# A change to a kernel

A Trainium2 kernel in raw Bass. Each change is traced through the code before it is run; then its result is given, and at the end why.

## The inputs

From the reference program:

~~~python
kernel_name = 'mk_prb_d2_jaxref_r8_9a049a'
~~~

The reference program's inputs, by name, type and shape:

~~~text
L0_attn_u: float32 [2, 2048, 128]
L0_attn_w_in: float32 [384, 128]
L0_attn_b_in: float32 [384]
L0_attn_conv_w: float32 [384, 3]
L0_attn_conv_b: float32 [384]
L0_attn_w1: float32 [64, 33]
L0_attn_b1: float32 [64]
L0_attn_w2: float32 [256, 64]
L0_attn_b2: float32 [256]
L0_attn_filt_bias: float32 [2, 128]
L0_attn_filt_decay: float32 [2, 128]
L0_attn_w_out: float32 [128, 128]
L0_attn_b_out: float32 [128]
L0_ffn_router_w: float32 [128, 8]
L0_ffn_router_bias: float32 []
L0_ffn_gate_w: float32 [8, 128, 64]
L0_ffn_up_w: float32 [8, 128, 64]
L0_ffn_down_w: float32 [8, 64, 128]
L0_ffn_s_gate_w: float32 [128, 256]
L0_ffn_s_up_w: float32 [128, 256]
L0_ffn_s_down_w: float32 [256, 128]
L1_attn_wq: float32 [128, 128]
L1_attn_bq: float32 [128]
L1_attn_wk: float32 [128, 128]
L1_attn_bk: float32 [128]
L1_attn_wv: float32 [128, 128]
L1_attn_bv: float32 [128]
L1_attn_wo: float32 [128, 128]
L1_attn_bo: float32 [128]
L1_ffn_W_A: float32 [8, 64, 128]
L1_ffn_W_B: float32 [8, 256, 64]
L1_ffn_W_up: float32 [8, 256, 128]
L1_ffn_W_down: float32 [8, 128, 256]
~~~

## The kernel

This version passes the check below. Parts that the changes do not touch are left out, as marked.

~~~python
import math
import numpy as np
import concourse.bass as bass
from concourse import mybir
from contextlib import ExitStack
F32 = mybir.dt.float32
F32R = mybir.dt.float32r
ALU = mybir.AluOpType
ACT = mybir.ActivationFunctionType
AX = mybir.AxisListType
P = 128
B, L, D = 2, 2048, 128
NI = L // P
T = B * NI
TOK = B * L
CH = 512
NCH = TOK // CH
TPC = CH // P
OD = 3 * D
K1 = 2 * NI
NK = K1 // 2 + 1
EMB, FH = 33, 64
# ... lines 23 to 26 left out
M1 = E1 * F1W // P
PAIRS = E1 // 2
EPS = 1e-5
XS_AT, GH_AT, RANK_AT, SUB_AT, EXP_AT, RW_AT, WT_AT = 0, 3, 8, 9, 11, 12, 14
Q_AT, QF_AT, ND_AT, WO_AT, OT_AT, BACK_AT, FIN_AT = 10, 12, 15, 2, 5, 7, 8
LAG = 3
XS0_AT, UP_AT, DN_AT, PREP_AT, COMP_AT = 4, 5, 10, 5, 6
STEPS = NCH + 5
ARENA_WORDS = 53000
ARENA_AT = 16640
Z_AT, SIN_AT = 4, 30
MAGIC = 12582912.0
PI2_HI = 6.28125
PI2_LO = 2 * math.pi - PI2_HI
PI_IN = 3.1415925
def hyena_moe_program(nc, x, w_inT, conv_w, conv_b, b_in, peT, w1T, b1, w2b, fdec, fbias, w_outT, b_out,
# ... lines 43 to 45 left out
    wexp = [nc.dram_tensor(f"expert_weights_{n}", (T, 8, P), F32, kind="Internal").ap() for n in range(2)]
    ctx = ExitStack()
    with ctx:
        words = [0]
        arena = nc.alloc_sbuf_tensor_at("arena", [P, ARENA_WORDS], F32, offset=ARENA_AT)
        def region(n):
            at = words[0]
            words[0] += -(-n // 8) * 8
            assert words[0] <= ARENA_WORDS, words[0]
            return at
        def view(at, *dims, parts=P):
            n = int(np.prod(dims))
            v = arena[0:parts, at:at + n]
            if len(dims) == 1:
                return v
            names = "abcd"[:len(dims)]
            return v.rearrange("p (%s) -> p %s" % (" ".join(names), " ".join(names)),
                               **{c: d for c, d in zip(names, dims)})
        def split_part(name, at, *dims):
            n = int(np.prod(dims))
            names = "abcd"[:len(dims)]
            t = nc.alloc_sbuf_tensor_at(name, [P, n], F32R, offset=ARENA_AT + 4 * at)
            return t[:, :].rearrange("p (%s) -> p %s" % (" ".join(names), " ".join(names)),
                                     **{c: d for c, d in zip(names, dims)})
        def split_view(name, at, *dims):
            return split_part(name + "_hi", at, *dims), split_part(name + "_lo", at + int(np.prod(dims)), *dims)
        IDENT = view(region(P), P)
        DFTB = view(region(K1 * 8), K1 * 8)
        IDFTB = view(region(NI * 4), NI * 4)
        NEGT = view(region(NI), NI)
        BEFORE = view(region(64), 8, 8)
        HEADS = view(region(P), P)
        EDGES = view(region(2), 2)
        ROUTB = view(region(1), 1)
        B1 = view(region(1), 1, parts=FH)
        BQ = view(region(1), 1)
        BO = view(region(1), 1)
        BOUT = view(region(D), D)
        ROUTW = view(region(E0), E0)
        MV = view(region(2 * T), T, 2)
        RSTD = view(region(T), T)
        STAT = view(region(6 * T), T, 6)
        HALF = view(region(16), 2, 8)
        SHIFT = view(region(2 * P), 2, P)
        rX = region(T * D)
        rG = region(T * 2 * D)
        rV = region(T * D)
# ... lines 93 to 97 left out
        X = view(rX, T, D)
        G = view(rG, T, 2, D)
        V = view(rV, T, D)
        VG = view(rV, B * 16, NI, 8)
        H = view(rH, NK, 2, 2 * D)
        A = view(rA, 2 * D // 4, K1, 4)
        XNT = view(rA, TOK + 2)
        XN = view(rY, T, D)
        MF = view(rF, NK, 3, P)
        MI = view(rI, NK, 3, P)
        FT = view(rY, 2, CH)
        ZT = view(rY, 4, CH)
        T1 = view(rY + 1024, 2, 2, 2 * D)
        T2 = view(rY + 2048, 2, 2, 2 * D)
        YS = view(rY + 3072, 2, 2, 2 * D)
        WRES = view(rH + 4096, 3, OD)
        RBIAS = view(rH + 4096 + 3 * OD, 3, OD)
        CWB = view(rH + 4096 + 6 * OD, 3, OD)
        BINB = view(rH + 4096 + 9 * OD, OD)
        CBB = view(rH + 4096 + 10 * OD, OD)
        WIN = view(rH + 3712, OD)
        PET = view(rH, L, parts=EMB)
        SINT = view(rH + L, L, parts=FH + 1)
        SIN64 = view(rH + L, L, parts=FH)
        DEC = view(rH + 2 * L, NI, 2 * D)
        ZF = SIN64
        ZN = view(rH + 2 * L, L, parts=FH)
        HT = view(rY, 2 * D // 8, NI, 8)
# ... lines 126 to 134 left out
        FDB = view(small, 2 * D)
        FBB = view(small + 2 * D, 2 * D)
        W1S = view(small + 4 * D, FH, parts=EMB)
        W2S = view(small + 4 * D + FH, 2 * D, parts=FH + 1)
        WOUT = view(small + 6 * D + FH, D)
        def router_scratch(at):
            return (view(at, T, 8), view(at + 256, T, 8), view(at + 512, T, 8), view(at + 768, T, 8),
                    view(at + 1024, T * 8), view(at + 1024, T, 8), view(at + 1280, 2, P), view(at + 1536, T),
                    view(at + 1536 + T, T))
        LOG, SCO, COR, RNK, WGT, WGT3, WTT, RED, RED2 = router_scratch(rH + L)
        CMP0 = (view(rI, T, 8, 8), view(rI + 2048, T, 8, 8))
        VT = view(rY + 3072, 2, CH)
        assert rY + 4096 == rF
        XNR = view(rY + 2048, 2, TPC, D)
        KVS = view(rH, 3, 2, 2 * P + 1)
        KEX = view(rH + 1544, 3, 2, P)
        KVB = view(rH + 2400, B, P)
        KSB = view(rH + 2656, B, P)
        KSC = view(rH + 2912, B, 1)
        XNT1 = view(rG, TOK)
        XHI, XLO = split_view("x", rG + TOK, 2, CH)
        ACC1 = view(rG + TOK + 4 * CH, 2, CH)
        TMP1 = view(rG + TOK + 6 * CH, 2, CH)
        GWH, GWL = split_view("gate_weights", rH + 3072, M1, P)
# ... lines 159 to 161 left out
        q0 = rA + 6144
        LOG1, SCO1, COR1, RNK1 = (view(q0 + 32 * n, TPC, 8) for n in range(4))
        WGT1, WGT13 = view(q0 + 128, TPC * 8), view(q0 + 128, TPC, 8)
        WTT1 = view(q0 + 160, P, parts=TPC * 8)
        RED11, RED12 = view(q0 + 288, TPC), view(q0 + 292, TPC)
        CMP1 = (view(q0 + 320, TPC, 8, 8), view(q0 + 576, TPC, 8, 8))
        QMN, QEX, QPS, DEN, ATT = (view(rV + CH * n, CH) for n in range(5))
        rW = rF
        WA1 = view(rW, PAIRS, P)
        WAT = view(rW + 512, PAIRS, P)
        WB1 = view(rW + 1024, M1, P)
        UP1 = view(rW + 3072, M1, P)
        DN1 = view(rW + 5120, M1, P)
        UPH, UPL = split_view("up_weights", rW + 7168, M1, P)
        w0 = rW + 7168 + 2 * M1 * P
        WQ = view(w0, P)
        WKV = view(w0 + P, 2 * P)
        WO = view(w0 + 3 * P, P)
        BKV = view(w0 + 4 * P, 2 * P)
        WAH, WAL = split_view("router_weights", w0 + 6 * P, PAIRS, P)
        assert w0 + 14 * P <= rI + NK * 3 * P
        DNH, DNL = split_view("down_weights", rW + 1024, M1, P)
        SG1 = view(rY, 2, CH)
        AM1 = view(rY + 1024, 2, CH)
        AML = split_part("activations_lo", rY + 2048, 4, CH)
        AMH = split_part("activations_hi", rH, 4, CH)
        OT1 = view(rV + 5 * CH, CH)
        ST1 = view(q0 + 832, 2, TPC, D)
        assert q0 + 832 + 2 * CH <= rY
        PS = [ctx.enter_context(nc.psum_tensor(f"bank{n}", [P, CH], F32)) for n in range(8)]
        def bank(n, *dims, at=0):
            n_words = int(np.prod(dims))
            v = PS[n][:, at:at + n_words]
            names = "abcd"[:len(dims)]
            return v if len(dims) == 1 else v.rearrange(
                "p (%s) -> p %s" % (" ".join(names), " ".join(names)), **{c: d for c, d in zip(names, dims)})
        def sem(name):
            return ctx.enter_context(nc.semaphore(name))
# ... lines 200 to 279 left out
        wt1_in = sem("wt1_in")
        st_wexp1 = sem("st_wexp1")
        wb_zero = sem("wb_zero")
        one_set = sem("one_set")
        kv_mm = sem("kv_mm")
        kv_bias = sem("kv_bias")
        k_min = sem("k_min")
        k_exp = sem("k_exp")
        k_fm = sem("k_fm")
        kvs_mm = sem("kvs_mm")
        kv_mask = sem("kv_mask")
        gh_mm = sem("gh_mm")
        sq_in = sem("sq_in")
        comp_mm = sem("comp_mm")
        gw_hi = sem("gw_hi")
        gw_lo = sem("gw_lo")
        up_hi = sem("up_hi")
        up_lo = sem("up_lo")
        dn_hi = sem("dn_hi")
        dn_lo = sem("dn_lo")
# ... lines 300 to 302 left out
        scaled = sem("scaled")
        am_in = sem("am_in")
        am_lo = sem("am_lo")
        x_hi = sem("x_hi")
        x_lo = sem("x_lo")
        q_mm = sem("q_mm")
        q_min = sem("q_min")
        q_relu = sem("q_relu")
        q_exp = sem("q_exp")
        q_fm = sem("q_fm")
        nd_mm = sem("nd_mm")
        att_in = sem("att_in")
        g1_mm = sem("g1_mm")
        u1_mm = sem("u1_mm")
# ... lines 317 to 322 left out
        N_CONST = 12 * 16
# ... lines 324 to 326 left out
        def a_bank(K):
            return PS[F1_BANKS[K % 4]][:, :]
        def a_slot(n):
            return arena[:, rA + CH * n:rA + CH * (n + 1)]
        def a_rows(s, n):
            return A[:, :, s:s + n, :].rearrange("p g s c -> p s g c")
        def h_blocks(j):
            return HT[:, :, 2 * j:2 * j + 2, :].rearrange("p g i c -> p i g c")
        def z_slots(k):
            return (0, 1) if k == 0 else (1, 1) if k == NK - 1 else (2 * k, 2)
        def add_down(dve, ck):
            dve.wait_ge(down_mm, N0 * (ck + 1))
            xs = X[:, TPC * ck:TPC * (ck + 1), :]
            nc.vector.tensor_tensor(out=xs, in0=bank(4 + ck % 2, TPC, D), in1=xs, op=ALU.add).then_inc(x_added, 1)
        outv = out.rearrange("b (i a) c -> a (b i) c", a=P)
        def store(sp, ck):
            sp.wait_ge(y_sum, ck + 1)
            sp.dma_start(outv[:, TPC * ck:TPC * (ck + 1), :], ST1[:, ck % 2]).then_inc(st_out[ck % 2], 16)
        def gate_bank(ck, t):
            return 6 if ck else 3 + t % 2
        def router_bank(ck):
            return 7 if ck else 3
        def gate_square(act, ck, t):
            act.wait_ge(gh_mm, TPC * ck + t + 1)
            if ck and t == 0:
                act.wait_ge(log1_in, TPC * ck)
            nc.scalar.activation(SQ1[:, t, :, :], bank(gate_bank(ck, t), E1, R1), ACT.Square).then_inc(sq_in, 1)
        def split_hi(act, ck):
            if ck >= 2:
                act.wait_ge(u1_mm, M1 * (ck - 1))
            else:
                act.wait_ge(xnt1_in, ck + 1)
            nc.scalar.activation(XHI[:, ck % 2, :], XNT1[:, CH * ck:CH * (ck + 1)], ACT.Copy).then_inc(x_hi, 1)
        def split_lo(pool, ck):
            pool.wait_ge(x_hi, ck + 1)
            nc.gpsimd.tensor_tensor(out=XLO[:, ck % 2, :], in0=XNT1[:, CH * ck:CH * (ck + 1)],
                                    in1=XHI[:, ck % 2, :].bitcast(F32), op=ALU.subtract).then_inc(x_lo, 1)
        def router_root(pool, ck, t):
            pool.wait_ge(log1_in, TPC * ck + t + 1)
            nc.gpsimd.tensor_tensor(out=SCO1[:, t, :], in0=LOG1[:, t, :], in1=HALF[:, 1, :], op=ALU.pow)\
              .then_inc(sqrt1, 1)
        def router_exp(act, ck):
            act.wait_ge(sub1, ck + 1)
            nc.scalar.activation(SCO1, SCO1, ACT.Exp).then_inc(exp1, 1)
        @block.sync
        def _(sp):
            xv = x.rearrange("b (i a) c -> a (b i) c", a=P)
            sp.dma_start(IDENT, ident).then_inc(ld_ident, 16)
            for n in range(4):
                sp.dma_start(X[:, 8 * n:8 * n + 8, :], xv[:, 8 * n:8 * n + 8, :]).then_inc(ld_x[n], 16)
            for dst, src in ((ROUTW, rout_w), (ROUTB, rout_b.partition_broadcast(P)),
                             (BEFORE, before), (EDGES, edges), (BOUT, b_out.partition_broadcast(P)), (DFTB, dft_b),
                             (IDFTB, idft_b), (NEGT, negt), (HEADS, heads), (B1, b1), (BQ, bq),
                             (BO, bo)):
                sp.dma_start(dst, src).then_inc(ld_const, 16)
            for dst, src in ((W1S, w1T), (W2S, w2b), (FDB, fdec.partition_broadcast(P)),
                             (FBB, fbias.partition_broadcast(P)), (WOUT, w_outT)):
                sp.dma_start(dst, src).then_inc(ld_filt, 16)
            sp.dma_start(PET, peT).then_inc(ld_pe, 16)
            sp.wait_ge(lnt_done, NCH)
            for dst, src in ((GW0, gate0), (UW0, up0), (DW0, down0)):
                sp.dma_start(dst, src).then_inc(ld_w0, 16)
            sp.dma_start(MF, dft_f).then_inc(ld_dft, 16)
            sp.wait_ge(rt_out, 2)
            sp.dma_start(wexp[0].rearrange("(n t) e a -> (t e) n a", n=2), WTT).then_inc(st_wexp, 16)
            sp.wait_ge(st_wexp, 16)
            sp.dma_start(MI, dft_i).then_inc(ld_idft, 16)
            for ck in range(NCH):
                for m in range(M0):
                    if ck:
                        sp.wait_ge(weighted, M0 * (ck - 1) + m + 1)
                    for e2 in range(2):
                        src = wexp[0][TPC * ck:TPC * (ck + 1), 2 * m + e2, :]
                        sp.dma_start(WB0[64 * e2:64 * e2 + 64, m, :].rearrange("p (t a) -> p t a", a=P),
                                     src.partition_broadcast(64)).then_inc(ld_wexp0[m], 16)
            sp.wait_ge(i1_mm, 2 * NK)
            sp.wait_ge(wb_zero, 1)
            for e in range(E1):
                h0 = 64 * (e % 2)
                sp.dma_start(WB1[h0:h0 + 64, 2 * e:2 * e + 2, :], w_b[e]).then_inc(ld_w1, 16)
            for dst, src in ((WA1, w_a), (WAT, w_at), (UP1, w_up), (DN1, w_dn), (WQ, wq), (WKV, wkv), (WO, wo),
                             (BKV, bkv.partition_broadcast(P))):
                sp.dma_start(dst, src).then_inc(ld_w1, 16)
            for ck in range(NCH):
                sp.wait_ge(wt1_in, ck + 1)
                sp.dma_start(wexp[1][TPC * ck:TPC * (ck + 1)].rearrange("t e a -> (t e) a"), WTT1)\
                  .then_inc(st_wexp1, 16)
                sp.wait_ge(st_wexp1, 16 * (ck + 1))
                for e in range(E1):
                    if ck:
                        sp.wait_ge(scaled, E1 * (ck - 1) + e + 1)
                    sp.dma_start(WBC1[:, e, :].rearrange("p (t a) -> p t a", a=P),
                                 wexp[1][TPC * ck:TPC * (ck + 1), e, :].partition_broadcast(P))\
                      .then_inc(ld_wexp1[e], 16)
                if ck >= 2:
                    store(sp, ck - 2)
            store(sp, NCH - 2)
            store(sp, NCH - 1)
            sp.wait_ge(st_out[0], 16 * NCH // 2)
            sp.wait_ge(st_out[1], 16 * NCH // 2)
        @block.gpsimd
        def _(pool):
            done = [0]
            def link(ins):
                done[0] += 1
                ins.then_inc(pool_chain, 1)
                pool.wait_ge(pool_chain, done[0])
            for dst, src in ((WIN, w_inT), (CWB, conv_w.rearrange("k o -> (k o)").partition_broadcast(P)
                                            .rearrange("p (k o) -> p k o", k=3)),
                             (BINB, b_in.partition_broadcast(P)), (CBB, conv_b.partition_broadcast(P))):
                pool.dma_start(dst, src).then_inc(ld_res, 16)
            nc.gpsimd.memset(SHIFT[:, :, :], 0.0).then_inc(half_set, 1)
            nc.gpsimd.memset(HALF[:, 0, :], -0.5).then_inc(half_set, 1)
            nc.gpsimd.memset(HALF[:, 1, :], 0.5).then_inc(half_set, 1)
            pool.wait_ge(ld_res, 64)
            for d in range(3):
                link(nc.gpsimd.tensor_tensor(out=WRES[:, d, :], in0=WIN, in1=CWB[:, d, :], op=ALU.mult))
            for n in range(4):
                pool.wait_ge(ln_var, n + 1)
                rs = RSTD[:, 8 * n:8 * n + 8]
                nc.gpsimd.tensor_tensor(out=rs, in0=rs, in1=HALF[:, 0, :], op=ALU.pow).then_inc(ln_rstd, 1)
            pool.wait_ge(ld_const, N_CONST)
            for d in range(3):
                link(nc.gpsimd.tensor_tensor(out=CWB[:, d, :], in0=BINB, in1=CWB[:, d, :], op=ALU.mult))
            link(nc.gpsimd.tensor_tensor(out=RBIAS[:, 0, :], in0=CWB[:, 0, :], in1=CWB[:, 1, :], op=ALU.add))
            link(nc.gpsimd.tensor_tensor(out=RBIAS[:, 0, :], in0=RBIAS[:, 0, :], in1=CWB[:, 2, :], op=ALU.add))
            link(nc.gpsimd.tensor_tensor(out=RBIAS[:, 0, :], in0=RBIAS[:, 0, :], in1=CBB, op=ALU.add))
            for n, d in ((1, 0), (2, 2)):
                link(nc.gpsimd.tensor_scalar(out=CWB[:, d, :], in0=CWB[:, d, :], scalar1=EDGES[:, n - 1:n],
# ... lines 456 to 463 left out
            for ck in range(NCH):
                for m in range(M0):
# ... lines 466 to 468 left out
                    nc.gpsimd.tensor_tensor(out=AM0[:, n % 3, :], in0=AM0[:, n % 3, :], in1=WB0[:, m, :],
                                            op=ALU.mult).then_inc(weighted, 1)
            for j in range(NI // 2):
                pool.wait_ge(h_dec, j + 1)
                hv = h_blocks(j)
                nc.gpsimd.tensor_tensor(out=hv, in0=hv, in1=FBB.rearrange("p (g c) -> p g c", c=8).unsqueeze(1)
                                        .broadcast_to((P, 2, 2 * D // 8, 8)),
                                        op=ALU.add).then_inc(h_ready, 1)
            for c in range(2):
                for k in range(NK):
# ... lines 479 to 485 left out
                    nc.gpsimd.tensor_tensor(out=YS[:, s, 1, :], in0=T1[:, s, 1, :], in1=T2[:, s, 0, :],
                                            op=ALU.add).then_inc(y_in, 1)
            pool.wait_ge(i1_mm, 2 * NK)
            nc.gpsimd.memset(WB1[:, :, :], 0.0).then_inc(wb_zero, 1)
            nc.gpsimd.memset(KVS[:, :, :, 2 * P:2 * P + 1], 1.0).then_inc(one_set, 1)
            for st in range(STEPS):
                if 1 <= st <= NCH:
                    pool.wait_ge(ln1_var, st)
                    rs = RSTD[:, TPC * (st - 1):TPC * st]
                    nc.gpsimd.tensor_tensor(out=rs, in0=rs, in1=HALF[:, 0, 0:TPC], op=ALU.pow).then_inc(ln1_rstd, 1)
                if 5 <= st < NCH + 5:
                    for j in (2 * (st - 5), 2 * (st - 5) + 1):
                        pool.wait_ge(k_exp, j + 1)
                        k = KVS[:, j % 3, :, 0:P]
                        nc.gpsimd.tensor_tensor(out=k, in0=k, in1=KEX[:, j % 3], op=ALU.add).then_inc(k_fm, 1)
                if 4 <= st < NCH + 4:
                    for j in (2 * (st - 4), 2 * (st - 4) + 1):
                        pool.wait_ge(kv_bias, j + 1)
                        if j >= 3:
                            pool.wait_ge(k_fm, j - 2)
                        nc.gpsimd.tensor_scalar(out=KEX[:, j % 3], in0=KVS[:, j % 3, :, 0:P], scalar1=0.0,
                                                scalar2=None, op0=ALU.min).then_inc(k_min, 1)
                if st == PREP_AT + 1:
                    for t in range(TPC):
                        router_root(pool, 0, t)
                if st == XS0_AT:
                    pool.wait_ge(wa_hi, 1)
                    nc.gpsimd.tensor_tensor(out=WAL[:, :, :], in0=WA1, in1=WAH[:, :, :].bitcast(F32),
                                            op=ALU.subtract).then_inc(wa_lo, 1)
                    split_lo(pool, 0)
                for at, whole, hi, lo, hi_in, lo_in in ((UP_AT, UP1, UPH, UPL, up_hi, up_lo),
                                                        (DN_AT, DN1, DNH, DNL, dn_hi, dn_lo)):
                    if st in (at, at + 1):
                        ms = slice(M1 // 2 * (st - at), M1 // 2 * (st - at + 1))
                        pool.wait_ge(hi_in, 1)
                        nc.gpsimd.tensor_tensor(out=lo[:, ms, :], in0=whole[:, ms, :], in1=hi[:, ms, :].bitcast(F32),
                                                op=ALU.subtract).then_inc(lo_in, 1)
            def accumulate(q):
                ck, e = divmod(q, E1)
                if e:
                    pool.wait_ge(scaled, q + 1)
                    acc = ACC1[:, ck % 2, :]
                    if e >= 2:
                        pool.wait_ge(summed, (E1 - 1) * ck + e - 1)
                    nc.gpsimd.tensor_tensor(out=acc, in0=acc, in1=TMP1[:, q % 2, :], op=ALU.add).then_inc(summed, 1)
            for n in range(NCH * M1 + LAG + 3):
                ck, m = divmod(n, M1)
# ... lines 533 to 546 left out
        def _(act):
# ... lines 548 to 551 left out
            act.wait_ge(rt_sub, 1)
            nc.scalar.activation(SCO, SCO, ACT.Exp).then_inc(rt_exp, 1)
            act.wait_ge(ld_filt, 80)
            for n in range(NCH * N0):
# ... lines 556 to 568 left out
            def block_copies(t):
                def ft(j):
                    J = 8 * t + j
                    act.wait_ge(f0_mm, J + 1)
                    if J >= 2:
                        act.wait_ge(f1_mm, 2 * (J - 1))
                    if t and j < 2:
                        act.wait_ge(i3_mm, 16 * (t - 1))
                    nc.scalar.activation(FT[:, J % 2, :], PS[6 + J % 2][:, :], ACT.Copy).then_inc(ft_in, 1)
                def a(j):
                    K = 16 * t + 2 * j + 1
                    act.wait_ge(f1_mm, K + 1)
                    nc.scalar.activation(a_slot(2 * j + 1), a_bank(K), ACT.Copy).then_inc(a_in[1], 1)
# ... lines 582 to 603 left out
            for st in range(STEPS):
# ... lines 605 to 609 left out
                if 3 <= st < NCH + 3:
                    j = st - 3
                    act.wait_ge(xnt1_mm, j + 1)
                    nc.scalar.activation(XNT1[:, CH * j:CH * (j + 1)], PS[0][:, :], ACT.Copy).then_inc(xnt1_in, 1)
                if 4 <= st < NCH + 4:
                    for j in (2 * (st - 4), 2 * (st - 4) + 1):
                        act.wait_ge(k_min, j + 1)
                        k = KVS[:, j % 3, :, 0:P]
                        nc.scalar.activation(k, k, ACT.Relu)
                        nc.scalar.activation(KEX[:, j % 3], KEX[:, j % 3], ACT.Exp).then_inc(k_exp, 1)
                if st == XS0_AT:
                    act.wait_ge(ld_w1, N_W1)
                    nc.scalar.activation(WAH[:, :, :], WA1, ACT.Copy).then_inc(wa_hi, 1)
                    split_hi(act, 0)
                if st == DN_AT:
                    act.wait_ge(comp_mm, PAIRS)
                    act.wait_ge(up_lo, 2)
                    nc.scalar.activation(DNH[:, :, :], DN1[:, :, :], ACT.Copy).then_inc(dn_hi, 1)
                if st == UP_AT:
                    nc.scalar.activation(UPH[:, :, :], UP1[:, :, :], ACT.Copy).then_inc(up_hi, 1)
                if st == PREP_AT:
                    for t in range(TPC):
                        gate_square(act, 0, t)
                if COMP_AT <= st < COMP_AT + PAIRS:
                    q = st - COMP_AT
                    act.wait_ge(comp_mm, q + 1)
                    nc.scalar.activation(GWH[:, 4 * q:4 * q + 4, :], bank(4, 4, P), ACT.Copy).then_inc(gw_hi, 1)
                if st == PREP_AT + 4:
                    router_exp(act, 0)
            for ck in range(NCH):
                for m in range(M1):
                    n = M1 * ck + m
                    act.wait_ge(g1_mm, n + 1)
                    if n >= 2:
# ... lines 644 to 648 left out
                        if GH_AT <= m < GH_AT + TPC:
                            gate_square(act, ck + 1, m - GH_AT)
                        if m == EXP_AT:
                            router_exp(act, ck + 1)
                    if m == Q_AT + 1:
                        act.wait_ge(q_mm, ck + 1)
                        act.wait_ge(q_min, ck + 1)
                        if ck:
                            act.wait_ge(nd_mm, ck)
                        nc.scalar.activation(QPS, PS[6][:, :], ACT.Relu, bias=BQ).then_inc(q_relu, 1)
                        nc.scalar.activation(QEX, QMN, ACT.Exp).then_inc(q_exp, 1)
        @block.vector
        def _(dve):
            done = [0]
            def link(ins):
                done[0] += 1
                ins.then_inc(dve_chain, 1)
                dve.wait_ge(dve_chain, done[0])
            def stats(t0, n):
                for t in range(t0, t0 + n):
                    ins = nc.vector.bn_stats(out=STAT[:, t, :], in_=X[:, t, :])
                link(ins)
                for t in range(t0, t0 + n):
                    ins = nc.vector.bn_aggr(out=MV[:, t, :], in_=STAT[:, t, :])
                link(ins)
                return nc.vector.tensor_scalar(out=RSTD[:, t0:t0 + n], in0=MV[:, t0:t0 + n, 1], scalar1=EPS,
                                               scalar2=None, op0=ALU.add)
            def normed(t, dst):
                return nc.vector.tensor_scalar(out=dst, in0=X[:, t, :], scalar1=MV[:, t, 0:1],
                                               scalar2=RSTD[:, t:t + 1], op0=ALU.subtract, op1=ALU.mult)
            def pairs_of(values, n):
                return (values.unsqueeze(2).broadcast_to((P, n, 8, 8)), values.unsqueeze(3).broadcast_to((P, n, 8, 8)))
            def rank_ties(values, ge, n):
                vj, ve = pairs_of(values, n)
                link(nc.vector.tensor_tensor(out=ge, in0=vj, in1=ve, op=ALU.is_ge))
                link(nc.vector.tensor_tensor(out=ge, in0=ge, in1=BEFORE.unsqueeze(1).broadcast_to((P, n, 8, 8)),
                                             op=ALU.mult))
            def rank_larger(values, ge, gt, n):
                vj, ve = pairs_of(values, n)
                link(nc.vector.tensor_tensor(out=gt, in0=vj, in1=ve, op=ALU.is_gt))
                link(nc.vector.tensor_tensor(out=ge, in0=ge, in1=gt, op=ALU.max))
            def chosen(ge, rnk, k):
                link(nc.vector.tensor_reduce(out=rnk, in_=ge, axis=AX.X, op=ALU.add))
                link(nc.vector.tensor_scalar(out=rnk, in0=rnk, scalar1=float(k), scalar2=None, op0=ALU.is_lt))
            def per_tile(v, n):
                return v.unsqueeze(2).broadcast_to((P, n, 8))
            def normalise(dst, src, red, inv, tiny, n):
                link(nc.vector.tensor_reduce(out=red, in_=src, axis=AX.X, op=ALU.add))
                if tiny:
                    link(nc.vector.tensor_scalar(out=red, in0=red, scalar1=tiny, scalar2=None, op0=ALU.add))
                link(nc.vector.reciprocal(inv, red))
                return nc.vector.tensor_tensor(out=dst, in0=src, in1=per_tile(inv, n), op=ALU.mult)
# ... lines 701 to 807 left out
            def block_copies(t):
                for j in range(8):
                    K = 16 * t + 2 * j
                    dve.wait_ge(f1_mm, K + 1)
                    nc.vector.tensor_copy(a_slot(2 * j), a_bank(K)).then_inc(a_in[0], 1)
# ... lines 813 to 816 left out
            for c in range(2):
# ... lines 818 to 832 left out
                for r in range(8):
                    R = 8 * c + r
# ... lines 835 to 847 left out
            def norm_sum(ck, t):
                dve.wait_ge(sq_in, TPC * ck + t + 1)
                nc.vector.tensor_reduce(out=LOG1[:, t, :], in_=SQ1[:, t, :, :], axis=AX.X, op=ALU.add)\
                  .then_inc(log1_in, 1)
            def router_rank(ck):
                dve.wait_ge(log1_in, TPC * (ck + 1))
                rank_ties(LOG1, CMP1[0], TPC)
                rank_larger(LOG1, *CMP1, TPC)
            def router_sub(ck):
                chosen(CMP1[0], RNK1, 2)
                dve.wait_ge(sqrt1, TPC * (ck + 1))
                link(nc.vector.tensor_reduce(out=RED11, in_=SCO1, axis=AX.X, op=ALU.max))
                nc.vector.tensor_tensor(out=SCO1, in0=SCO1, in1=per_tile(RED11, TPC), op=ALU.subtract)\
                  .then_inc(sub1, 1)
            def router_weights(ck):
                dve.wait_ge(exp1, ck + 1)
                link(nc.vector.tensor_tensor(out=COR1, in0=RNK1, in1=SCO1, op=ALU.mult))
                normalise(WGT13, COR1, RED11, RED12, None, TPC).then_inc(w1_in, 1)
            def weights_out(ck):
                dve.wait_ge(wt1_mm, ck + 1)
                if ck:
                    dve.wait_ge(st_wexp1, 16 * ck)
                nc.vector.tensor_copy(WTT1, PS[router_bank(ck)][0:TPC * 8, 0:P]).then_inc(wt1_in, 1)
            dve.wait_ge(one_set, 1)
            for st in range(1, STEPS):
                if st <= NCH:
                    j = st - 1
                    dve.wait_ge(o_mm, j + 1)
                    xs = X[:, TPC * j:TPC * (j + 1), :]
                    nc.vector.tensor_tensor(out=xs, in0=bank(7, TPC, D), in1=xs, op=ALU.add).then_inc(o_added, 1)
                    dve.wait_ge(o_added, j + 1)
                    stats(TPC * j, TPC).then_inc(ln1_var, 1)
                if 4 <= st < NCH + 4:
                    for j in (2 * (st - 4), 2 * (st - 4) + 1):
# ... lines 882 to 884 left out
                        nc.vector.tensor_tensor(out=KVS[:, j % 3, :, 0:2 * P], in0=bank(1 + j % 2, 2, 2 * P),
                                                in1=BKV.unsqueeze(1).broadcast_to((P, 2, 2 * P)), op=ALU.add)\
                          .then_inc(kv_bias, 1)
                if st <= NCH:
                    j = st - 1
# ... lines 890 to 900 left out
                                            op=ALU.subtract).then_inc(gw_lo, 1)
                if st == PREP_AT + 1:
                    for t in range(TPC):
                        norm_sum(0, t)
                if st == PREP_AT + 2:
                    router_rank(0)
                if st == PREP_AT + 3:
                    router_sub(0)
                if st == PREP_AT + 4:
                    router_weights(0)
                if st == PREP_AT + 6:
                    weights_out(0)
            dve.wait_ge(kvs_mm, T)
            for b in range(B):
                nc.vector.tensor_tensor(out=KVB[:, b, :], in0=PS[5][:, 256 * b:256 * b + P], in1=HEADS, op=ALU.mult)
                link(nc.vector.tensor_copy(KSC[:, b, :], PS[5][:, 256 * b + P:256 * b + P + 1]))
                nc.vector.tensor_scalar(out=KSB[:, b, :], in0=HEADS, scalar1=KSC[:, b, :], scalar2=None,
                                        op0=ALU.mult).then_inc(kv_mask, 1)
            def scale(q):
                ck, e = divmod(q, E1)
                dve.wait_ge(down1_mm, 2 * (q + 1))
                dve.wait_ge(ld_wexp1[e], 16 * (ck + 1))
                if e == 0 and ck >= 2:
                    dve.wait_ge(ot_in, ck - 1)
                if e and q >= 2:
                    dve.wait_ge(summed, (E1 - 1) * ck + max(e - 2, 0))
                nc.vector.tensor_tensor(out=TMP1[:, q % 2, :] if e else ACC1[:, ck % 2, :], in0=PS[4 + q % 2][:, :],
                                        in1=WBC1[:, e, :], op=ALU.mult).then_inc(scaled, 1)
            def total(ck):
                dve.wait_ge(wo_mm, ck + 1)
                dve.wait_ge(summed, (E1 - 1) * (ck + 1))
                if ck:
                    dve.wait_ge(y_mm, ck)
                nc.vector.scalar_tensor_tensor(out=OT1, in0=PS[7][:, :], scalar=BO, in1=ACC1[:, ck % 2, :],
                                               op0=ALU.add, op1=ALU.add).then_inc(ot_in, 1)
            def finish(ck):
                dve.wait_ge(y_mm, ck + 1)
                if ck >= 2:
                    dve.wait_ge(st_out[ck % 2], 16 * (ck // 2))
                nc.vector.tensor_tensor(out=ST1[:, ck % 2], in0=bank(7, TPC, D),
                                        in1=X[:, TPC * ck:TPC * (ck + 1), :], op=ALU.add).then_inc(y_sum, 1)
            for n in range(NCH * M1 + LAG + 2):
                ck, m = divmod(n, M1)
                if ck < NCH:
# ... lines 945 to 952 left out
                    nc.vector.tensor_tensor(out=AMH[:, n % 4, :], in0=PS[2 + n % 2][:, :], in1=SG1[:, n % 2, :],
                                            op=ALU.mult).then_inc(mult1, 1)
                if n >= LAG + 2 and (n - LAG - 2) % 2 == 0:
                    scale((n - LAG - 2) // 2)
# ... lines 957 to 966 left out
                        router_sub(ck + 1)
                    if m == RW_AT:
                        router_weights(ck + 1)
                    if m == WT_AT:
                        weights_out(ck + 1)
                if ck < NCH:
                    if m == Q_AT:
                        dve.wait_ge(q_mm, ck + 1)
                        nc.vector.tensor_scalar(out=QMN, in0=PS[6][:, :], scalar1=BQ, scalar2=0.0,
                                                op0=ALU.add, op1=ALU.min).then_inc(q_min, 1)
                    if m == QF_AT:
                        dve.wait_ge(q_exp, ck + 1)
                        nc.vector.tensor_tensor(out=QPS, in0=QPS, in1=QEX, op=ALU.add).then_inc(q_fm, 1)
                    if m == ND_AT:
                        dve.wait_ge(nd_mm, ck + 1)
                        link(nc.vector.tensor_scalar(out=DEN, in0=PS[7][:, :], scalar1=1e-6, scalar2=None,
                                                     op0=ALU.add))
                        for h in range(2):
                            hs = slice(CH // 2 * h, CH // 2 * (h + 1))
                            ins = nc.vector.reciprocal(DEN[:, hs], DEN[:, hs])
                        link(ins)
                        if ck:
                            dve.wait_ge(wo_mm, ck)
                        nc.vector.tensor_tensor(out=ATT, in0=PS[6][:, :], in1=DEN, op=ALU.mult).then_inc(att_in, 1)
            total(NCH - 1)
            finish(NCH - 1)
        @block.tensor
        def _(pe):
# ... lines 995 to 1029 left out
            def down0_step(n):
                ck, m = divmod(n, N0)
                if m < M0:
                    pe.wait_ge(weighted, M0 * ck + m + 1)
                else:
                    pe.wait_ge(mult_done, n + 1)
                if m == 0 and ck >= 2:
                    pe.wait_ge(x_added, ck - 1)
                for t in range(TPC):
                    ins = mm(PS[4 + ck % 2][:, D * t:D * (t + 1)], AM0[:, n % 3, P * t:P * (t + 1)],
                             DW0[:, m, :], start=(m == 0 and t == 0), stop=(m == N0 - 1), skip_group_check=True)
                ins.then_inc(down_mm, 1)
# ... lines 1042 to 1076 left out
            def block_dft(t, src):
                def transposes(j):
                    J = 8 * t + j
                    if t >= 2 and j % 4 == 0:
                        pe.wait_ge(gated, 8 * (t - 2) + j + 4)
                    if J >= 2:
                        pe.wait_ge(ft_in, J - 1)
                    for n in range(4):
                        g = 4 * j + n
                        ins = nc.tensor.transpose(PS[6 + J % 2][:, P * n:P * (n + 1)], src[:, g], IDENT)
                    ins.then_inc(f0_mm, 1)
                def rows(j):
                    J = 8 * t + j
                    pe.wait_ge(ft_in, J + 1)
                    for h in range(2):
                        K = 2 * J + h
# ... lines 1093 to 1108 left out
            def inner_dft(k, n):
                o = bank(n, 2, 2 * D)
                s, rows = z_slots(k)
                if rows == 1:
                    mm(o[:, 0, :], MF[:, k, 0, :], a_rows(s, 1), start=True, stop=True)
                    return mm(o[:, 1, :], MF[:, k, 1, :], a_rows(s, 1), start=True, stop=True)
                mm(PS[n][:, :], MF[:, k, 0, :], a_rows(s, 2), start=True, stop=False, skip_group_check=True)
                mm(o[:, 1, :], MF[:, k, 1, :], a_rows(s, 1), start=False, stop=False, skip_group_check=True)
                return mm(o[:, 0, :], MF[:, k, 2, :], a_rows(s + 1, 1), start=False, stop=True, skip_group_check=True)
            def inner_idft(k, n, ys):
                o = bank(n, 2, 2 * D)
                if z_slots(k)[1] == 1:
                    mm(o[:, 0, :], MI[:, k, 0, :], ys[:, 0, :], start=True, stop=False)
                    return mm(o[:, 0, :], MI[:, k, 1, :], ys[:, 1, :], start=False, stop=True)
                mm(PS[n][:, :], MI[:, k, 0, :], ys, start=True, stop=False, skip_group_check=True)
                mm(o[:, 0, :], MI[:, k, 1, :], ys[:, 1, :], start=False, stop=False, skip_group_check=True)
                return mm(o[:, 1, :], MI[:, k, 2, :], ys[:, 0, :], start=False, stop=True, skip_group_check=True)
# ... lines 1126 to 1136 left out
            for c in range(2):
# ... lines 1138 to 1151 left out
                for p in range(18):
# ... lines 1153 to 1159 left out
                    if p >= 2:
                        q = 16 * c + p - 2
                        pe.wait_ge(zt_in, q + 1)
                        R = q // 2
# ... lines 1164 to 1169 left out
            def split_product(o, left, right, start=True, stop=True):
                (lh, ll), (rh, rl) = left, right
                mm(o, lh, rh, start=start, stop=False)
                mm(o, lh, rl, start=False, stop=False)
                return mm(o, ll, rh, start=False, stop=stop)
            def gates(ck, t):
                if ck:
                    pe.wait_ge(sq_in, TPC * ck + t)
                elif t >= 2:
                    pe.wait_ge(sq_in, t - 1)
                if t == 0:
                    pe.wait_ge(x_lo, ck + 1)
                at = slice(P * t, P * (t + 1))
                split_product(PS[gate_bank(ck, t)][:, :], (XHI[:, ck % 2, at], XLO[:, ck % 2, at]),
                              (WAH[:, :, :], WAL[:, :, :])).then_inc(gh_mm, 1)
            def weights_back(ck):
                pe.wait_ge(w1_in, ck + 1)
                nc.tensor.transpose(PS[router_bank(ck)][0:TPC * 8, 0:P], WGT1, IDENT).then_inc(wt1_mm, 1)
            for st in range(STEPS):
# ... lines 1189 to 1205 left out
                if 4 <= st < NCH + 4:
# ... lines 1207 to 1209 left out
                    for j in (2 * (st - 4), 2 * (st - 4) + 1):
                        if j >= 2:
                            pe.wait_ge(kv_bias, j - 1)
                        for i in range(2):
                            t = 2 * j + i
# ... lines 1215 to 1227 left out
                if 5 <= st < NCH + 5:
                    for i in (2 * (st - 5), 2 * (st - 5) + 1):
                        pe.wait_ge(k_fm, i + 1)
                        for h in range(2):
                            t = 2 * i + h
# ... lines 1233 to 1242 left out
                    else:
                        pe.wait_ge(sq_in, TPC)
                    for n in range(2):
                        ins = mm(bank(4, 4, P)[:, 2 * n:2 * n + 2, :], WAT[:, q, :],
                                 WB1[:, 4 * q + 2 * n:4 * q + 2 * n + 2, :], start=True, stop=True)
                    ins.then_inc(comp_mm, 1)
                if st == PREP_AT + 5:
                    weights_back(0)
            def down1_step(n):
                q, m = divmod(n, 2)
                if m == 0 and q >= 2:
                    pe.wait_ge(scaled, q - 1)
                pe.wait_ge(am_lo, n + 1)
                w, s = n % M1, n % 4
                split_product(PS[4 + q % 2][:, :], (DNH[:, w, :], DNL[:, w, :]), (AMH[:, s, :], AML[:, s, :]),
                              start=(m == 0), stop=(m == 1)).then_inc(down1_mm, 1)
            def attention_out(ck):
                pe.wait_ge(att_in, ck + 1)
                mm(PS[7][:, :], WO, ATT, start=True, stop=True).then_inc(wo_mm, 1)
            def back(ck):
                pe.wait_ge(ot_in, ck + 1)
                for t in range(TPC):
                    ins = nc.tensor.transpose(PS[7][:, P * t:P * (t + 1)], OT1[:, P * t:P * (t + 1)], IDENT)
                ins.then_inc(y_mm, 1)
            pe.wait_ge(kv_mask, B)
            pe.wait_ge(wt1_in, 1)
            pe.wait_ge(gw_lo, PAIRS)
            pe.wait_ge(up_lo, 2)
            pe.wait_ge(dn_lo, 2)
            for n in range(NCH * M1 + LAG):
                ck, m = divmod(n, M1)
                if n < NCH * M1:
                    x = (XHI[:, ck % 2, :], XLO[:, ck % 2, :])
                    if n >= 2:
                        pe.wait_ge(silu1, n - 1)
# ... lines 1278 to 1292 left out
                if ck < NCH:
                    if m == Q_AT:
                        pe.wait_ge(sq_in, TPC * min(ck + 2, NCH))
                        mm(PS[6][:, :], WQ, XNT1[:, CH * ck:CH * (ck + 1)], start=True, stop=True).then_inc(q_mm, 1)
                    if m == ND_AT:
                        b = ck // (NCH // B)
                        pe.wait_ge(q_fm, ck + 1)
                        pe.wait_ge(wt1_in, min(ck + 2, NCH))
                        mm(PS[6][:, :], KVB[:, b, :], QPS, start=True, stop=True)
                        mm(PS[7][:, :], KSB[:, b, :], QPS, start=True, stop=True).then_inc(nd_mm, 1)
            back(NCH - 1)
_OUT = ((B, L, D), "float32")
# ... lines 1305 to 1328 left out
    before = np.broadcast_to((np.arange(8)[None, :] < np.arange(8)[:, None]), (P, 8, 8))
# ... lines 1330 to 1335 left out
def kernel(**inputs):
# ... lines 1337 to 1344 left out
    def pairs(m):
        return m.transpose(1, 0, 2).reshape(D, M0, P)
# ... lines 1347 to 1366 left out
    for name, v in arrays.items():
        v = np.ascontiguousarray(v)
        fed[f"in_{name}"] = v
        args.append(nc.dram_tensor(f"in_{name}", v.shape, mybir.dt.from_np(v.dtype), kind="ExternalInput").ap())
    args.append(nc.dram_tensor("out_0", _OUT[0], F32, kind="ExternalOutput").ap())
# ... lines 1372 to 1375 left out
~~~

## The check

Each version is built for the chip and then run in the instruction-level simulator with its race detector on. The run must end, and the outputs must be finite and agree with the reference within bounds. A version can fail by a data race, a semaphore race, a deadlock, NaN or inf, wrong values, a read of memory that it has not written, or a refusal by the build. The simulator fills memory that was never written with NaN and refuses most reads of bytes that still belong to an earlier tile.

## Change 1, to the kernel above

~~~diff
--- before.py
+++ after.py
@@ -30,7 +30,8 @@
 XS_AT, GH_AT, RANK_AT, SUB_AT, EXP_AT, RW_AT, WT_AT = 0, 3, 8, 9, 11, 12, 14
 Q_AT, QF_AT, ND_AT, WO_AT, OT_AT, BACK_AT, FIN_AT = 10, 12, 15, 2, 5, 7, 8
 LAG = 3
-XS0_AT, UP_AT, DN_AT, PREP_AT, COMP_AT = 4, 5, 10, 5, 6
+XS0_AT, UP_AT, DN_AT, PREP_AT, COMP_AT = 4, 5, 9, 5, 5
+W_PARTS = 4
 STEPS = NCH + 5
 ARENA_WORDS = 53000
 ARENA_AT = 16640
@@ -165,7 +166,7 @@
         WTT1 = view(q0 + 160, P, parts=TPC * 8)
         RED11, RED12 = view(q0 + 288, TPC), view(q0 + 292, TPC)
         CMP1 = (view(q0 + 320, TPC, 8, 8), view(q0 + 576, TPC, 8, 8))
-        QMN, QEX, QPS, DEN, ATT = (view(rV + CH * n, CH) for n in range(5))
+        QEX, QPS, DEN, ATT = (view(rV + CH * n, CH) for n in range(4))
         rW = rF
         WA1 = view(rW, PAIRS, P)
         WAT = view(rW + 512, PAIRS, P)
@@ -185,7 +186,7 @@
         AM1 = view(rY + 1024, 2, CH)
         AML = split_part("activations_lo", rY + 2048, 4, CH)
         AMH = split_part("activations_hi", rH, 4, CH)
-        OT1 = view(rV + 5 * CH, CH)
+        OT1 = view(rV + 4 * CH, CH)
         ST1 = view(q0 + 832, 2, TPC, D)
         assert q0 + 832 + 2 * CH <= rY
         PS = [ctx.enter_context(nc.psum_tensor(f"bank{n}", [P, CH], F32)) for n in range(8)]
@@ -286,6 +287,7 @@
         k_min = sem("k_min")
         k_exp = sem("k_exp")
         k_fm = sem("k_fm")
+        k_raw = sem("k_raw")
         kvs_mm = sem("kvs_mm")
         kv_mask = sem("kv_mask")
         gh_mm = sem("gh_mm")
@@ -306,8 +308,6 @@
         x_hi = sem("x_hi")
         x_lo = sem("x_lo")
         q_mm = sem("q_mm")
-        q_min = sem("q_min")
-        q_relu = sem("q_relu")
         q_exp = sem("q_exp")
         q_fm = sem("q_fm")
         nd_mm = sem("nd_mm")
@@ -493,30 +493,25 @@
                     pool.wait_ge(ln1_var, st)
                     rs = RSTD[:, TPC * (st - 1):TPC * st]
                     nc.gpsimd.tensor_tensor(out=rs, in0=rs, in1=HALF[:, 0, 0:TPC], op=ALU.pow).then_inc(ln1_rstd, 1)
-                if 5 <= st < NCH + 5:
-                    for j in (2 * (st - 5), 2 * (st - 5) + 1):
+                if 4 <= st < NCH + 4:
+                    for j in (2 * (st - 4), 2 * (st - 4) + 1):
                         pool.wait_ge(k_exp, j + 1)
                         k = KVS[:, j % 3, :, 0:P]
+                        nc.gpsimd.tensor_scalar(out=KEX[:, j % 3], in0=KEX[:, j % 3], scalar1=1.0,
+                                                scalar2=None, op0=ALU.min).then_inc(k_min, 1)
+                        pool.wait_ge(k_min, j + 1)
                         nc.gpsimd.tensor_tensor(out=k, in0=k, in1=KEX[:, j % 3], op=ALU.add).then_inc(k_fm, 1)
-                if 4 <= st < NCH + 4:
-                    for j in (2 * (st - 4), 2 * (st - 4) + 1):
-                        pool.wait_ge(kv_bias, j + 1)
-                        if j >= 3:
-                            pool.wait_ge(k_fm, j - 2)
-                        nc.gpsimd.tensor_scalar(out=KEX[:, j % 3], in0=KVS[:, j % 3, :, 0:P], scalar1=0.0,
-                                                scalar2=None, op0=ALU.min).then_inc(k_min, 1)
-                if st == PREP_AT + 1:
-                    for t in range(TPC):
-                        router_root(pool, 0, t)
                 if st == XS0_AT:
                     pool.wait_ge(wa_hi, 1)
                     nc.gpsimd.tensor_tensor(out=WAL[:, :, :], in0=WA1, in1=WAH[:, :, :].bitcast(F32),
                                             op=ALU.subtract).then_inc(wa_lo, 1)
                     split_lo(pool, 0)
+                if PREP_AT < st <= PREP_AT + TPC:
+                    router_root(pool, 0, st - PREP_AT - 1)
                 for at, whole, hi, lo, hi_in, lo_in in ((UP_AT, UP1, UPH, UPL, up_hi, up_lo),
                                                         (DN_AT, DN1, DNH, DNL, dn_hi, dn_lo)):
-                    if st in (at, at + 1):
-                        ms = slice(M1 // 2 * (st - at), M1 // 2 * (st - at + 1))
+                    if at <= st < at + W_PARTS:
+                        ms = slice(M1 // W_PARTS * (st - at), M1 // W_PARTS * (st - at + 1))
                         pool.wait_ge(hi_in, 1)
                         nc.gpsimd.tensor_tensor(out=lo[:, ms, :], in0=whole[:, ms, :], in1=hi[:, ms, :].bitcast(F32),
                                                 op=ALU.subtract).then_inc(lo_in, 1)
@@ -613,17 +608,20 @@
                     nc.scalar.activation(XNT1[:, CH * j:CH * (j + 1)], PS[0][:, :], ACT.Copy).then_inc(xnt1_in, 1)
                 if 4 <= st < NCH + 4:
                     for j in (2 * (st - 4), 2 * (st - 4) + 1):
-                        act.wait_ge(k_min, j + 1)
+                        act.wait_ge(kv_bias, j + 1)
+                        if j >= 3:
+                            act.wait_ge(k_fm, j - 2)
                         k = KVS[:, j % 3, :, 0:P]
-                        nc.scalar.activation(k, k, ACT.Relu)
-                        nc.scalar.activation(KEX[:, j % 3], KEX[:, j % 3], ACT.Exp).then_inc(k_exp, 1)
+                        nc.scalar.activation(KEX[:, j % 3], k, ACT.Exp).then_inc(k_raw, 1)
+                        act.wait_ge(k_raw, j + 1)
+                        nc.scalar.activation(k, k, ACT.Relu).then_inc(k_exp, 1)
                 if st == XS0_AT:
                     act.wait_ge(ld_w1, N_W1)
                     nc.scalar.activation(WAH[:, :, :], WA1, ACT.Copy).then_inc(wa_hi, 1)
                     split_hi(act, 0)
                 if st == DN_AT:
                     act.wait_ge(comp_mm, PAIRS)
-                    act.wait_ge(up_lo, 2)
+                    act.wait_ge(up_lo, W_PARTS)
                     nc.scalar.activation(DNH[:, :, :], DN1[:, :, :], ACT.Copy).then_inc(dn_hi, 1)
                 if st == UP_AT:
                     nc.scalar.activation(UPH[:, :, :], UP1[:, :, :], ACT.Copy).then_inc(up_hi, 1)
@@ -652,11 +650,10 @@
                             router_exp(act, ck + 1)
                     if m == Q_AT + 1:
                         act.wait_ge(q_mm, ck + 1)
-                        act.wait_ge(q_min, ck + 1)
                         if ck:
                             act.wait_ge(nd_mm, ck)
-                        nc.scalar.activation(QPS, PS[6][:, :], ACT.Relu, bias=BQ).then_inc(q_relu, 1)
-                        nc.scalar.activation(QEX, QMN, ACT.Exp).then_inc(q_exp, 1)
+                        nc.scalar.activation(QEX, PS[6][:, :], ACT.Exp, bias=BQ)
+                        nc.scalar.activation(QPS, PS[6][:, :], ACT.Relu, bias=BQ).then_inc(q_exp, 1)
         @block.vector
         def _(dve):
             done = [0]
@@ -970,13 +967,10 @@
                     if m == WT_AT:
                         weights_out(ck + 1)
                 if ck < NCH:
-                    if m == Q_AT:
-                        dve.wait_ge(q_mm, ck + 1)
-                        nc.vector.tensor_scalar(out=QMN, in0=PS[6][:, :], scalar1=BQ, scalar2=0.0,
-                                                op0=ALU.add, op1=ALU.min).then_inc(q_min, 1)
                     if m == QF_AT:
                         dve.wait_ge(q_exp, ck + 1)
-                        nc.vector.tensor_tensor(out=QPS, in0=QPS, in1=QEX, op=ALU.add).then_inc(q_fm, 1)
+                        nc.vector.scalar_tensor_tensor(out=QPS, in0=QEX, scalar=1.0, in1=QPS, op0=ALU.min,
+                                                       op1=ALU.add).then_inc(q_fm, 1)
                     if m == ND_AT:
                         dve.wait_ge(nd_mm, ck + 1)
                         link(nc.vector.tensor_scalar(out=DEN, in0=PS[7][:, :], scalar1=1e-6, scalar2=None,
@@ -1267,8 +1261,8 @@
             pe.wait_ge(kv_mask, B)
             pe.wait_ge(wt1_in, 1)
             pe.wait_ge(gw_lo, PAIRS)
-            pe.wait_ge(up_lo, 2)
-            pe.wait_ge(dn_lo, 2)
+            pe.wait_ge(up_lo, W_PARTS)
+            pe.wait_ge(dn_lo, W_PARTS)
             for n in range(NCH * M1 + LAG):
                 ck, m = divmod(n, M1)
                 if n < NCH * M1:
~~~

### Trace

1. Hunks in order.
   - Constants: `DN_AT` 10 to 9, `COMP_AT` 6 to 5, new `W_PARTS = 4`.
   - Views: `QMN` removed; `QEX, QPS, DEN, ATT` move down to rV+0 to rV+3·CH, and `OT1` to rV+4·CH.
   - Semaphores: `k_raw` added; `q_min` and `q_relu` removed.
   - Pool: the clamp of `KEX` now follows the exponential and joins the add to `k` at `4 <= st`; `router_root(pool, 0, t)` goes from all four at st 6 to one per step, placed after the k loop; weight lows in four parts.
   - ACT: waits `kv_bias` and `k_fm`, Exp into `KEX`, then Relu in place; `up_lo` wait is 4; the q path uses Exp and Relu from bank 6.
   - DVE: q minimum removed; `QPS` formed by `scalar_tensor_tensor`.
   - PE: `up_lo` and `dn_lo` waits become 4.

2. Numbers needed: TOK = 4096, NCH = 8, TPC = 4, T = 32, `STEPS` = 13, so st runs 0 to 12. `w_b[e]` fills slots 2e and 2e+1; with the eight expert columns of `WGT13`, M1 is 16 and PAIRS is 4 (the definition lines of E1 are left out, but `4 * q + 4` and these shapes agree).

3. `COMP_AT` 5: does the first compose matmul wait on something later in PE order? At q = 0 PE does `pe.wait_ge(sq_in, TPC)`, and the four gates of chunk 0 must be issued earlier in st 5. The gates call is in left-out lines. It cannot follow the compose within the step, since the printed code goes straight from `comp_mm` to `weights_back`. ACT runs `gate_square(act, 0, t)` for st 5 before its `comp_mm` wait. `sq_in` = 4 also means ACT has finished reading banks 3 and 4 before the compose writes bank 4. The printed lines show no fault; the remaining DVE lines for `gw_lo` are partly left out.

4. Weight parts: does every slot get its low half? UP: st 5, 6, 7, 8 give slices 0:4, 4:8, 8:12, 12:16. DN: st 9, 10, 11, 12 give the same, and 12 is the last step. Counts reach 4 and 4, matching PE's waits. DNH lies over WB1 and DNL over UP1. ACT waits `comp_mm` 4 and `up_lo` 4 before writing DNH, and Pool writes DNL only after `dn_hi`. The readers of the overlaid bytes are finished, so these overlays close.

5. k path data order: ACT Exp reads `k` and writes `KEX`; `act.wait_ge(k_raw, j + 1)` holds Relu back until Exp has completed. Pool waits `k_exp`, clamps `KEX`, waits its own `k_min`, then adds. That self-wait also covers the warning in the Trainium skill's GPSIMD page that consecutive Pool instructions are not a barrier between Q7 cores. Reuse of `KEX[j % 3]` for j >= 3 waits `k_fm` j-2, the add of j-3. All Pool operands are SBUF, so the engine restriction on PSUM is not touched.

6. q path: QEX and QPS are both from bank 6, with the increment only on Relu. The Trainium skill's PSUM page calls the ScalarE queue strict FIFO; the two write different buffers, and DVE waits `q_exp`. Rewriting QEX at ck >= 1 waits `nd_mm` ck, which follows `q_fm` ck, after DVE's read. PE's ND write of bank 6 follows `q_fm`. `scalar_tensor_tensor` has two SBUF inputs starting at partition 0 and an immediate. Computing min(exp(x), 1) + relu(x) equals the old exp(min(x, 0)) + relu(x), even where exp grows large; an infinity there is possible only for very large x.

7. Router roots: is the new schedule still ahead of its reader? `if PREP_AT < st <= PREP_AT + TPC` gives st 6, 7, 8, 9 with t 0, 1, 2, 3. Thus `sqrt1` becomes 1, 2, 3 by the end of Pool's st 8, and 4 only in st 9. The reader is DVE: `if st == PREP_AT + 3: router_sub(0)`, that is st 8, with `dve.wait_ge(sqrt1, TPC * (ck + 1))`, value 4. Previously all four roots were in Pool's st 6. DVE at the end of st 8 therefore depends on Pool's st 9. This alone is no cycle, so what Pool must pass before that root is the question.

8. Pool in st 9. The `ln1_var` part is skipped, since st 9 exceeds NCH. The k loop comes before `router_root` in program order: `4 <= 9 < 12`, so j = 10 and 11. Its first line is `pool.wait_ge(k_exp, 11)`.

9. Who provides `k_exp` 11? ACT's Relu for j = 10, also in st 9, after `act.wait_ge(kv_bias, 11)`. Who provides `kv_bias` 11? DVE's add for j = 10, since DVE's loop uses j = 2·(st-4): st 8 covers j 8 and 9, leaving `kv_bias` at 10, and j = 10 belongs to st 9. DVE reaches st 9 only after `router_sub(0)` at the end of st 8.

10. The ring: DVE in st 8 waits `sqrt1` 4; Pool in st 9 waits `k_exp` 11 ahead of the fourth root; ACT in st 9 waits `kv_bias` 11; DVE's st 9 add sits behind its own wait. Can another increment break it? `sqrt1` is raised in `router_root` only as printed; the later chunks' calls belong to Pool's main loop, after all its steps. `kv_bias` is raised by the one add and `k_exp` by the one Relu. No reordering is available, because each engine's waits are met in program order. Earlier steps do not avoid it: at st 6 to 8 Pool's k loops need only DVE adds of the same step, which precede DVE's router calls, so the run arrives at st 8 and stops there.

11. Remaining spots: `OT1` at rV+4·CH to 5·CH is clear of `ATT` at 3·CH to 4·CH. A missed `QMN`, `q_min` or `q_relu` use in left-out lines cannot be seen.

12. Weighing: the data ordering, weight splits and overlays hold as printed. The fourth router root was placed behind Pool's st 9 k loop while its reader stayed at DVE's st 8, and this closes a cycle through ACT on every schedule. The forecast is a deadlock in the step loop, before any main-loop output.

Verdict before the run: it deadlocks (chance of passing: 3 in 100).

### Result

The version deadlocked.

~~~text
DeadlockException: Deadlock detected!
simulate(): machine quiescent with 35 timeline(s) still parked — deadlock:
  core 0 I-1969: parked on SemWait { wait: SyncWait { sync_type: semaphore, id: 200, ant_name: Some("kv_bias"), wait_mode: sem_ge_imm, wait_value: Some(11), wait_reg: None }, receive_overhead_ns: 4 }
  core 0 I-208: parked on SemWait { wait: SyncWait { sync_type: semaphore, id: 195, ant_name: Some("wt1_in"), wait_mode: sem_ge_imm, wait_value: Some(1), wait_reg: None }, receive_overhead_ns: 0 }
  core 0 I-3491: parked on SemWait { wait: SyncWait { sync_type: semaphore, id: 190, ant_name: Some("sqrt1"), wait_mode: sem_ge_imm, wait_value: Some(4), wait_reg: None }, receive_overhead_ns: 7 }
  core 0 I-6821: parked on SemWait { wait: SyncWait { sync_type: semaphore, id: 200, ant_name: Some("kv_bias"), wait_mode: sem_ge_imm, wait_value: Some(11), wait_reg: None }, receive_overhead_ns: 29 }
  core 0 I-747: parked on SemWait { wait: SyncWait { sync_type: semaphore, id: 202, ant_name: Some("k_exp"), wait_mode: sem_ge_imm, wait_value: Some(11), wait_reg: None }, receive_overhead_ns: 35 }
[cut]
~~~

## Trying a fix

Steps 7 to 10 found this ring. The message shows `sqrt1` awaited at 4, `kv_bias` at 11 and `k_exp` at 11; the tail is cut. The fourth `router_root` must precede Pool's key loop in step 9. Moving it there keeps one root per step.

~~~diff
--- before.py
+++ after.py
@@ -494,4 +494,6 @@
                     rs = RSTD[:, TPC * (st - 1):TPC * st]
                     nc.gpsimd.tensor_tensor(out=rs, in0=rs, in1=HALF[:, 0, 0:TPC], op=ALU.pow).then_inc(ln1_rstd, 1)
+                if PREP_AT < st <= PREP_AT + TPC:
+                    router_root(pool, 0, st - PREP_AT - 1)
                 if 4 <= st < NCH + 4:
                     for j in (2 * (st - 4), 2 * (st - 4) + 1):
@@ -507,6 +509,4 @@
                                             op=ALU.subtract).then_inc(wa_lo, 1)
                     split_lo(pool, 0)
-                if PREP_AT < st <= PREP_AT + TPC:
-                    router_root(pool, 0, st - PREP_AT - 1)
                 for at, whole, hi, lo, hi_in, lo_in in ((UP_AT, UP1, UPH, UPL, up_hi, up_lo),
                                                         (DN_AT, DN1, DNH, DNL, dn_hi, dn_lo)):
~~~

Pool finishes step 8 with `k_exp` 10, which rests on vector adds ahead of `router_sub(0)`. It then raises `sqrt1` to 4 before asking for `k_exp` 11. The new risk is step 6, where the root waits for `norm_sum` ahead of Pool's key work; the printed vector waits need only earlier Pool steps or the preceding `ln1_rstd`. Left-out waits and a hidden main-loop fault remain, but a pass is likely. Chance of passing: 87 in 100.

The patched version produced NaN or inf.

~~~text
NonfiniteError: dt.float32@bank6_set:[[512, 128], [1, 512]]_acted has 361 nonfinite elements, 0.55084228515625%
~~~

### A second try, on top of the first

The first fault is gone: the run passes the step loop, and a second one that it hid shows. The message names a full-bank `bank6_set` operand with 361 nonfinite elements after an activation. In the main loop ACT reads `PS[6][:, :]` at `Q_AT + 1`, and the change takes `ACT.Exp` of the unclamped sum there. Likely 361 sums are too large for a finite fp32 exponential; `ALU.min` with 1.0 comes only afterwards, on DVE. Step 6 saw the possibility. A repair must bound the argument. DVE can form the minimum in `QEX`, so no `QMN` view returns. The key exponential has the same slip, though no key failure was reported; two negated activations bound it on ACT, so Pool's clamp still follows.

~~~diff
--- before.py
+++ after.py
@@ -309,4 +309,5 @@
         x_lo = sem("x_lo")
         q_mm = sem("q_mm")
+        q_min = sem("q_min")
         q_exp = sem("q_exp")
         q_fm = sem("q_fm")
@@ -613,6 +614,8 @@
                             act.wait_ge(k_fm, j - 2)
                         k = KVS[:, j % 3, :, 0:P]
-                        nc.scalar.activation(KEX[:, j % 3], k, ACT.Exp).then_inc(k_raw, 1)
-                        act.wait_ge(k_raw, j + 1)
+                        nc.scalar.activation(KEX[:, j % 3], k, ACT.Relu, scale=-1.0).then_inc(k_raw, 1)
+                        act.wait_ge(k_raw, 2 * j + 1)
+                        nc.scalar.activation(KEX[:, j % 3], KEX[:, j % 3], ACT.Exp, scale=-1.0).then_inc(k_raw, 1)
+                        act.wait_ge(k_raw, 2 * j + 2)
                         nc.scalar.activation(k, k, ACT.Relu).then_inc(k_exp, 1)
                 if st == XS0_AT:
@@ -651,7 +654,8 @@
                     if m == Q_AT + 1:
                         act.wait_ge(q_mm, ck + 1)
+                        act.wait_ge(q_min, ck + 1)
                         if ck:
                             act.wait_ge(nd_mm, ck)
-                        nc.scalar.activation(QEX, PS[6][:, :], ACT.Exp, bias=BQ)
+                        nc.scalar.activation(QEX, QEX, ACT.Exp)
                         nc.scalar.activation(QPS, PS[6][:, :], ACT.Relu, bias=BQ).then_inc(q_exp, 1)
         @block.vector
@@ -968,4 +972,8 @@
                         weights_out(ck + 1)
                 if ck < NCH:
+                    if m == Q_AT:
+                        dve.wait_ge(q_mm, ck + 1)
+                        nc.vector.tensor_scalar(out=QEX, in0=PS[6][:, :], scalar1=BQ, scalar2=0.0,
+                                                op0=ALU.add, op1=ALU.min).then_inc(q_min, 1)
                     if m == QF_AT:
                         dve.wait_ge(q_exp, ck + 1)
~~~

Both exponentials now take arguments of at most zero, so neither can overflow. `q_min` orders DVE's write before ACT's read and keeps their reads of bank 6 apart. DVE rewrites `QEX` only after the previous `nd_mm`, which follows `q_fm`. `k_raw` rises twice per key group, matching its new waits. The new risks are the negative scale, the in-place reuse and some later fault not yet reached; these weigh less than the restored bound. Chance of passing: 86 in 100.

The patched version passed the check.

The run confirms that the ring is gone and that bounding the arguments removes the nonfinite values; the patched version was not run on a chip. It removes both faults that the check reported. If the overflow gives +inf, `ALU.min` with 1.0 still makes it 1, so bounding the arguments may change no output on a chip. The patch gives up part of the change: the query minimum returns to DVE, and keys gain an activation. The key edit was not tested alone, and both clamps at 1.0 are now redundant. The first try's "preceding `ln1_rstd`" wait on DVE rests on left-out lines.

## Why change 1 failed

Each engine runs its own instruction stream and meets its waits in program order. Before the change all four roots lay in Pool's step 6, two steps ahead of `router_sub(0)`. The Trainium skill's page on debugging hangs names an unsatisfiable set of waits as a cause, so a chip would hang too (not run).

The second fault has its own rule: a bound on a result does not bound the value on the way to it. The kernel took min(x, 0) before the exponential; the change took min(exp(x), 1), equal in exact arithmetic, but with an fp32 intermediate that can overflow. The check refuses that intermediate even if the later minimum would bring it back to 1. What a chip would put out there was not run.

The trace in hindsight. The forecast of a deadlock was right, and steps 7 to 10 decided it. Step 6 named the infinity but set it aside as needing very large x, and step 12 carried no risk from it; with the drawn inputs the check refused the bank 6 activation once the ring was gone. Step 2's M1 and PAIRS, step 3's place of the gates call and its q = 0 branch, and step 10's later `router_root` calls rested on left-out lines. Step 6 also leaned on a FIFO queue for the completion of the first activation. The last run passed with the overlays of DNH and DNL in place, but with the exponentials' arguments bounded, so it does not vouch for the change's own order of exponential and clamp.

To carry over. When work is spread over more steps of per-engine loops, find the step of its last increment and the step of its reader's wait, then check what the producing engine must first wait for in that step: if that needs, directly or through other engines, work that the reader does only after its wait, the loops deadlock. When a clamp moves from before an exponential to after it, ask also whether the unclamped argument keeps the intermediate finite.
